# A change to a kernel

A Trainium2 kernel in raw Bass. Each change is traced through the code before it is run; then its result is given, and at the end why.

## The inputs

From the reference program:

~~~python
kernel_name = 'mk_adj_preln_d2_adj_512_ac8174'
_drawn_inputs = setup_inputs
def setup_inputs(seed: int = 0):
    np.random.seed(seed)
    _w = jnp.asarray
    def _rec_inputs():
        import jax
        import jax.numpy as jnp
        _gk = jax.random.key(seed)
        x = -0.0002928 + 1 * jax.random.normal(jax.random.fold_in(_gk, 1), (3327, 512), jnp.float32)
        _a = jax.random.bernoulli(jax.random.fold_in(_gk, 2), 0.00961827, (3327, 3327))
        _a = jnp.logical_or(_a, jnp.eye(3327, dtype=bool))
        _af = _a.astype(jnp.float32)
        adj = _af
        return x, adj
    x, adj = _rec_inputs()
    def _L0_gnn_setup():
        import jax, jax.numpy as jnp
        import numpy as np
        N = 8192
        F_IN = 512
        F_OUT = 512
        DENSITY = 0.01
        key = jax.random.key(seed)
        k_x, k_adj, k_w, k_b = jax.random.split(key, 4)
        input_features = jax.random.normal(k_x, (N, F_IN), dtype=jnp.float32)
        adj = (jax.random.uniform(k_adj, (N, N)) < DENSITY).astype(jnp.float32)
        idx = jnp.arange(N)
        adj = adj.at[idx, idx].set(1.0)
        W = jax.random.normal(k_w, (F_IN, F_OUT), dtype=jnp.float32) / np.sqrt(F_IN)
        b = jax.random.normal(k_b, (F_OUT,), dtype=jnp.float32) * 0.01
        return {'input_features': input_features, 'adj': adj, 'W': W, 'b': b}
    _L0_gnn_all = _L0_gnn_setup()
    _L0_gnn_in = {k: v for k, v in _L0_gnn_all.items() if k in ('W', 'b', )}
    del _L0_gnn_all
    def _L1_gnn_setup():
        import jax, jax.numpy as jnp
        import numpy as np
        N_HEADS = 4
        N_HIDDEN = 512
        SLOPE = 0.01
        NEG = -1000000000.0
        key = jax.random.key(seed)
        k1, k2, k3, k4 = jax.random.split(key, 4)
        N, F_IN = (8192, 512)
        h = jax.random.normal(k1, (N, F_IN), dtype=jnp.float32)
        W = jax.random.normal(k2, (F_IN, N_HIDDEN * N_HEADS), dtype=jnp.float32) * 0.05
        a = jax.random.normal(k3, (N_HEADS, 2 * N_HIDDEN, 1), dtype=jnp.float32) * 0.05
        adj_mat = jnp.where(jax.random.uniform(k4, (N, N)) < 0.01, 0.0, NEG).astype(jnp.float32)
        return {'h': h, 'adj_mat': adj_mat, 'W': W, 'a': a}
    _L1_gnn_all = _L1_gnn_setup()
    _L1_gnn_in = {k: v for k, v in _L1_gnn_all.items() if k in ('W', 'a', )}
    del _L1_gnn_all
    return {
        "x": x,
        "adj": adj,
        "L0_gnn_W": _L0_gnn_in["W"],
        "L0_gnn_b": _L0_gnn_in["b"],
        "L1_gnn_W": _L1_gnn_in["W"],
        "L1_gnn_a": _L1_gnn_in["a"],
    }
def setup_inputs(seed=0):
    import zlib
    import numpy as np
    out = dict(_drawn_inputs(seed))
    spreads = {}
    factors = {'L0_gnn_b': 6.089, 'L1_gnn_a': 5.031}
    for name, (base, spread) in spreads.items():
        noise = np.random.default_rng([zlib.crc32(name.encode()), seed]).standard_normal(out[name].shape)
        drawn = base * np.exp(spread * noise) if base else spread * noise
        out[name] = jnp.asarray(drawn.astype(out[name].dtype))
    for name, factor in factors.items():
        out[name] = (out[name] * factor).astype(out[name].dtype)
    return out
~~~

## The kernel

This version passes the check below. Parts that the changes do not touch are left out, as marked.

~~~python
from contextlib import ExitStack
import concourse.bass as bass
from concourse import mybir
F32 = mybir.dt.float32
F16 = mybir.dt.float16
ALU = mybir.AluOpType
ACT = mybir.ActivationFunctionType
AX_X = mybir.AxisListType.X
RMAX = bass.bass_isa.ReduceOp.max
N = 3327
P = 128
NT = (N + P - 1) // P
NP = NT * P
LASTP = N - (NT - 1) * P
D = 512
KT = D // P
H = 4
PAIRS = NT // 2
BW = 512
NB = (NP + BW - 1) // BW
FULL = NP // BW
LASTW = NP - FULL * BW
IT = BW // P
EPS = 1e-5
SLOPE = 0.01
HS = 2.0 ** 11
PS = 2.0 ** 15
ZS = 2.0 ** -27
WS = 2.0 ** 15
COEF = 1.0 / (ZS * HS * WS * H)
TINY = 1e-30
LOWEST = -3.0e38
ADJ_RING = 4
A_RING = 2
T_RING = 3
HL_RING = 3
def width(b):
    return BW if not isinstance(b, int) or b < FULL else LASTW
def ring_loop(eng, total, ring, body):
    for slot in range(ring):
        body(slot, slot, 0)
    with eng.Fori(1, total // ring) as turn:
        for slot in range(ring):
            body(turn * ring + slot, slot, turn)
    for slot in range(total % ring):
        body(total // ring * ring + slot, slot, total // ring)
def slot_uses(total, ring, slot):
    return total // ring + (slot < total % ring)
def gnn_kernel(nc, x, adjT, W0, b0, W1, a1, out):
    x1_dram = nc.dram_tensor("x1_dram", (NP, D), F32, kind="Internal").ap()
    rows_dram = nc.dram_tensor("rows_dram", (2 * H + 1, NP), F32, kind="Internal").ap()
    x_t = x.rearrange("(t p) d -> p t d", p=P)
    x1_t = x1_dram.rearrange("(t p) d -> p t d", p=P)
    adj_t = adjT.rearrange("(t p) i -> p t i", p=P)
    with ExitStack() as ctx:
        def sb(name, size, dt):
            return ctx.enter_context(nc.sbuf_tensor(name, [P, size], dt))
        def sem(name):
            return ctx.enter_context(nc.semaphore(name))
        h_reg = sb("h_reg", 2 * NT * D, F16)
        x_reg = sb("x_reg", NT * BW, F32)
        w_reg = sb("w_reg", 2 * KT * H * D, F16)
        ring_reg = sb("ring_reg", 8 * BW, F32)
        z_reg = sb("z_reg", 2 * KT * BW, F16)
        t_reg = sb("t_reg", 2 * T_RING * BW, F32)
        hl_reg = sb("hl_reg", HL_RING * 4 * BW, F16)
        ao_reg = sb("ao_reg", 8 * BW, F32)
        row_reg = sb("row_reg", BW, F32)
# ... lines 69 to 78 stand in the diff
        s0t = z_reg[:].bitcast(F32).rearrange("p (k i) -> p k i", k=KT)
        adj_max = ao_reg[:, 0:NP]
        adj_cnt = hl_reg[:, 0:NP]
        b0_bc = row_reg[:]
        x_ring = t_reg[:].rearrange("p (s u d) -> p s u d", s=3, u=2)
        ln1_stage = ring_reg[:].rearrange("p (s u d) -> p s u d", s=4, u=2)
        ht_ring = hl_reg[:].bitcast(F32).rearrange("p (s k i) -> p s k i", s=6, k=KT)
# ... lines 86 to 92 left out
        ident = sb("ident", P, F32)
        ones32 = sb("ones32", 1, F32)
        ones16 = sb("ones16", 1, F16)
        valid = sb("valid", NT, F32)
        invalid = sb("invalid", 1, F32)
        junk = hl_reg[:, NP:NP + 2 * BW].rearrange("p (u i) -> p u i", u=2)
        credits = sb("credits", 16, F32)
# ... lines 100 to 102 left out
        ve = sb("ve", NT, F32)
        sd = sb("sd", NT, F32)
        y0 = sb("y0", NT, F32)
        y1 = sb("y1", NT, F32)
# ... lines 107 to 113 stand in the diff
        coef0 = sb("coef0", 1, F32)
        degp = sb("degp", NT * NB, F32)
        deg = sb("deg", NT, F32)
# ... lines 117 to 128 left out
        mv3 = mv[:].rearrange("p (t c) -> p t c", c=2)
        bst3 = bst[:].rearrange("p (t c) -> p t c", c=6)
        wa3 = wa[:].rearrange("p (k r) -> p k r", k=KT)
        degp3 = degp[:].rearrange("p (t b) -> p t b", b=NB)
# ... lines 133 to 137 left out
        o_ps = ctx.enter_context(nc.psum_tensor("o_ps", [P, 3, 512], F32))
        c_ps = ctx.enter_context(nc.psum_tensor("c_ps", [P, 512], F32))
        s_var = sem("s_var")
        s_sqrt = sem("s_sqrt")
        s_ln = sem("s_ln")
        dve_step = sem("dve_step")
        steps = [0]
        def link(dve, ins):
# ... lines 146 to 260 stand in the diff
        mx_done = sem("mx_done")
        cnt_done = sem("cnt_done")
        a_ready = sem("a_ready")
        a_pe = sem("a_pe")
        a_act = sem("a_act")
# ... lines 266 to 268 left out
        cnt_sb = sem("cnt_sb")
        o0_done = sem("o0_done")
        o0_out = sem("o0_out")
        MX0 = 2 * (ADJ_RING + 1)
        with nc.Block() as block:
            @block.sync
            def _(sp):
                def load(b, p, slot, turn):
                    W = width(b)
                    g = b * PAIRS + p
                    sp.wait_ge(mx_done, MX0 + 2 * (g - back(slot, turn)) + 2)
                    sp.dma_start(adj_ring[:, slot, :, 0:W],
                                 adj_t[:, bass.ds(p * 2, 2), bass.ds(b * BW, W)]).then_inc(adj_in[slot], 16)
                def back(slot, turn):
# ... lines 283 to 303 stand in the diff
                    g = b * PAIRS + p
                    cols = bass.ds(b * BW, W)
                    dve.wait_ge(adj_in[slot], (b * slot_uses(PAIRS, ADJ_RING, slot) + turn + 1) * 16)
                    dve.wait_ge(a_pe, g + 1)
                    dve.wait_ge(a_act, g * 2 + 2)
                    for u in range(2):
                        nc.vector.tensor_scalar(a_ring[:, g % A_RING, u, 0:W], adj_ring[:, slot, u, 0:W], 0.0,
                                                valid[:, bass.ds(p * 2 + u, 1)], ALU.not_equal,
                                                ALU.mult).then_inc(a_ready, 1)
# ... lines 313 to 320 left out
                def head(b):
                    for p in range(3):
                        pair(b, p, p, 0)
                def rest(b):
                    pair(b, 3, 3, 0)
                    with dve.Fori(1, PAIRS // ADJ_RING) as turn:
                        for slot in range(ADJ_RING):
                            pair(b, turn * ADJ_RING + slot, slot, turn)
                    pair(b, PAIRS - 1, 0, PAIRS // ADJ_RING)
                def evacuate(b):
                    W = width(b)
                    n = W // P
                    dve.wait_ge(cnt_ps, b + 1)
                    nc.vector.tensor_copy(cnt_col[:, 0:n], c_ps[:, 0:n]).then_inc(cnt_sb, 1)
                    dve.wait_ge(cnt_sb, b + 2)
                    for it in range(n):
                        f = b * IT + it
                        dve.wait_ge(o0_done, f + 2)
# ... lines 339 to 353 stand in the diff
                for b in (FULL - 1, FULL):
                    rest(b)
                    if b < FULL:
                        head(b + 1)
# ... lines 358 to 373 stand in the diff
                            act.wait_ge(s0_bank, b * (KT - 1) + k + 1)
                        else:
# ... lines 376 to 389 stand in the diff
                            pe.wait_ge(s0_out, evacuated * KT + k + 1)
                        for u in range(2):
                            for s in range(2):
                                mm = nc.tensor.matmul(
                                    z_ps[:, k, 0:W], h16[:, s, p * 2 + u, k * P:(k + 1) * P],
                                    a_ring[:, g % A_RING, u, 0:W], start=first and u == 0 and s == 0,
                                    stop=last and u == 1 and s == 1)
                        if k == KT - 1:
                            mm.then_inc(a_pe, 1)
                        elif last:
                            mm.then_inc(s0_bank, 1)
                def project(b):
# ... lines 402 to 410 left out
                    for it in range(n):
                        f = b * IT + it
                        pe.wait_ge(o0_out, f + 1)
                        for k in range(KT):
                            mm = nc.tensor.matmul(o_ps[:, it % 2], s0t[:, k, it * P:(it + 1) * P], w0_sb[:, k],
                                                  start=k == 0, stop=k == KT - 1)
# ... lines 417 to 428 stand in the diff
                    pair(b, PAIRS - 1, last=True)
                    if b < FULL:
                        pair(b + 1, 0, first=True, evacuated=b)
# ... lines 432 to 434 left out
        x1_bst = sem("x1_bst")
        s_mv1 = sem("s_mv1")
# ... lines 437 to 439 left out
        st1_ready = sem("st1_ready")
        st1_split = sem("st1_split")
        hi1_done = sem("hi1_done")
        tr_ps = sem("tr_ps")
        tr_sb = sem("tr_sb")
        sd_ps = sem("sd_ps")
# ... lines 446 to 449 left out
        s_uarg = sem("s_uarg")
        s_uexp = sem("s_uexp")
        s_rows = sem("s_rows")
# ... lines 453 to 458 stand in the diff
        row_stage = row_reg[:, 0:2 * P].rearrange("p (a i) -> p a i", a=2)
        with nc.Block() as block:
            @block.sync
            def _(sp):
                def load(p, slot, turn):
                    if not (isinstance(turn, int) and turn == 0):
                        sp.wait_ge(x1_ready, p * 2 - 4)
                    sp.dma_start(x_ring[:, slot], x_t[:, bass.ds(p * 2, 2), :]).then_inc(x_in1[slot], 16)
                def store(p):
                    sp.wait_ge(x1_ready, p * 2 + 2)
                    sp.dma_start(x1_t[:, bass.ds(p * 2, 2), :], xs[:, bass.ds(p * 2, 2)]).then_inc(x1_out, 16)
# ... lines 470 to 478 left out
                sp.wait_ge(rt_sb, 2)
                rows_v = rows_dram.rearrange("r (t i) -> (r t) i", i=P)
                for a in range(2):
                    sp.dma_start(rows_v[a * RH:(a + 1) * RH, :], row_stage[0:RH, a]).then_inc(rows_out, 16)
                sp.wait_ge(rows_out, 32)
                sp.wait_ge(x1_out, 16 * PAIRS)
            @block.gpsimd
            def _(pool):
                pool.wait_ge(s_dmx, 1)
# ... lines 488 to 511 stand in the diff
                        nc.scalar.activation(vv4[:, q, h], dn3[:, h], ACT.Exp, scale=f).then_inc(s_vv, 1)
                act.wait_ge(s_uarg, 2 * H)
                nc.scalar.activation(rows[:, 0:2 * H * NT], rows[:, 0:2 * H * NT], ACT.Exp).then_inc(s_uexp, 1)
                for a in range(2):
                    act.wait_ge(rt_ps, a + 1)
                    nc.scalar.activation(row_stage[0:RH, a], o_ps[0:RH, a, 0:P], ACT.Copy).then_inc(rt_sb, 1)
            @block.tensor
            def _(pe):
                for n, (t0, t1) in enumerate(max_groups):
                    if n >= KT:
                        pe.wait_ge(mt_red, n - KT + 1)
                    for t in range(t0, t1):
                        mm = nc.tensor.transpose(z_ps[:, n % KT, (t - t0) * P:(t - t0 + 1) * P],
                                                 adj_max[:, t * P:(t + 1) * P], ident[:])
                    mm.then_inc(mt_ps, 1)
                def scores(t):
                    pe.wait_ge(tr_sb, t + 1)
                    for k in range(KT):
                        mm = nc.tensor.matmul(c_ps[:, t * 2 * H:(t + 1) * 2 * H], ht_ring[:, t % 6, k], wa3[:, k],
                                              start=k == 0, stop=k == KT - 1)
                    mm.then_inc(sd_ps, 1)
                for t in range(NT):
                    pe.wait_ge(st1_ready, t + 1)
                    if t >= 3:
                        pe.wait_ge(tr_sb, t - 2)
                    for k in range(KT):
                        mm = nc.tensor.transpose(o_ps[:, t % 3, k * P:(k + 1) * P],
                                                 ln1_stage[:, (t // 2) % 4, t % 2, k * P:(k + 1) * P], ident[:])
                    mm.then_inc(tr_ps, 1)
                    if t >= 1:
                        scores(t - 1)
                scores(NT - 1)
                pe.wait_ge(s_rows, 1)
                pe.wait_ge(tr_sb, NT)
                for a in range(2):
                    nc.tensor.transpose(o_ps[0:RH, a, 0:P], rows[:, a * RH:(a + 1) * RH],
                                        ident[:]).then_inc(rt_ps, 1)
            @block.vector
            def _(dve):
# ... lines 551 to 553 left out
                def x1_pair(p, slot, turn):
                    dve.wait_ge(x_in1[slot], (turn + 1) * 16)
                    for u in range(2):
                        t = p * 2 + u
                        nc.vector.scalar_tensor_tensor(out=xs[:, t], in0=xs[:, t], scalar=rdeg[:, bass.ds(t, 1)],
                                                       in1=x_ring[:, slot, u], op0=ALU.mult,
                                                       op1=ALU.add).then_inc(x1_ready, 1)
                    for u in range(2):
# ... lines 562 to 585 stand in the diff
                                        ALU.max).then_inc(s_dmx, 1)
                dve.wait_ge(s_dall, 1)
                for h in range(H):
                    nc.vector.tensor_scalar(dn3[:, h], sdc3[:, :, 2 * h + 1], dall[:, 2 * h + 1:2 * h + 2], None,
                                            ALU.subtract).then_inc(s_dn, 1)
                for h in range(H):
                    link(dve, nc.vector.tensor_scalar(qq[:], sdc3[:, :, 2 * h], dall[:, 2 * h + 1:2 * h + 2], None,
                                                      ALU.add))
                    link(dve, nc.vector.scalar_tensor_tensor(out=lk[:], in0=qq[:], scalar=SLOPE, in1=qq[:],
                                                             op0=ALU.mult, op1=ALU.max))
                    nc.vector.tensor_tensor(rows3[:, 2 * h], qq[:], lk[:], ALU.subtract).then_inc(s_uarg, 1)
                    nc.vector.scalar_tensor_tensor(out=rows3[:, 2 * h + 1], in0=qq[:], scalar=SLOPE, in1=lk[:],
                                                   op0=ALU.mult, op1=ALU.subtract).then_inc(s_uarg, 1)
                    dve.wait_ge(s_uarg, 2 * h + 2)
                dve.wait_ge(s_vv, 2 * H)
                link(dve, nc.vector.tensor_scalar(vv[:].rearrange("p (r t) -> p r t", t=NT)[:, :, NT - 1],
                                                  vv[:].rearrange("p (r t) -> p r t", t=NT)[:, :, NT - 1],
                                                  valid[:, NT - 1:NT], None, ALU.mult))
                dve.wait_ge(s_uexp, 1)
                nc.vector.tensor_scalar(rows[:, 0:2 * H * NT], rows[:, 0:2 * H * NT], PS, None,
                                        ALU.mult).then_inc(s_rows, 1)
# ... lines 607 to 647 left out
        def blocks(eng, body, first=0):
# ... lines 649 to 654 left out
        with nc.Block() as block:
# ... lines 656 to 710 left out
            def _(pool):
                def body(b):
                    for p in range(PAIRS):
                        pool.wait_ge(e_in[p], (b + 1) * 16)
                        pool.wait_ge(mb_in, (b + 1) * 16)
                        nc.gpsimd.tensor_tensor(ticks[:, p:p + 1], ones32[:], ones32[:], ALU.add).then_inc(e_here, 1)
                blocks(pool, body)
# ... lines 718 to 745 left out
                def evacuate(b, h):
                    W = width(b)
                    q = b * H + h
                    act.wait_ge(o_done, o_before(b, h) + 1)
                    for k in range(KT):
                        if k < KT - 1:
                            act.wait_ge(z_bank, q * (KT - 1) + k + 1)
                        else:
                            act.wait_ge(hl_free, (q + 1) * PAIRS + HL_RING)
                        nc.scalar.activation(z16[:, 0, k, 0:W], z_ps[:, k, 0:W], ACT.Copy,
                                             scale=ZS).then_inc(z_hi, 1)
# ... lines 757 to 773 left out
                def body(b):
                    for h in range(H):
                        segment(b, h)
                blocks(act, body, first=1)
            @block.vector
            def _(dve):
# ... lines 780 to 886 left out
                def body(b):
                    for h in range(H):
                        segment(b, h)
                blocks(dve, body, first=1)
            @block.tensor
            def _(pe):
                def pair(b, h, p, first=False, last=False, before=None):
# ... lines 894 to 910 left out
                def project(b, h):
# ... lines 912 to 922 left out
                    for it in range(n):
                        pe.wait_ge(o_out, o_before(b, h) + 2 + (it >= 3))
# ... lines 925 to 931 stand in the diff
                    with pe.Fori(1, PAIRS - 1) as p:
                        pair(b, h, p)
                    pair(b, h, PAIRS - 1, last=True)
# ... lines 935 to 939 left out
                def body(b):
                    for h in range(H):
                        segment(b, h)
# ... lines 943 to 966 left out
~~~

## The check

Each version is built for the chip and then run in the instruction-level simulator with its race detector on. The run must end, and the outputs must be finite and agree with the reference within bounds. A version can fail by a data race, a semaphore race, a deadlock, NaN or inf, wrong values, a read of memory that it has not written, or a refusal by the build. The simulator fills memory that was never written with NaN and refuses most reads of bytes that still belong to an earlier tile. The race detector takes semaphore waits and drains, with what follows from them, as order. Queue order serves between TensorE's matmuls and transposes, except in the row-tile case below; on another engine it does not order a compute instruction's write after an earlier compute instruction's read, whatever the distance. It also counts as data races, when nothing orders them, two engines on one PSUM bank and 32-partition quadrant, reads included; two matmuls from different row tiles of one tiling mode into one bank and quadrant; and two Pool instructions in which different Q7 cores both read or both write the same 16 partitions, the cores being counted from each operand's start partition. A wait on an engine's compute instruction covers its earlier compute instructions. Most reads of SBUF or PSUM bytes last written under another tensor's name are refused, padding included.

## Change 1, to the kernel above

~~~diff
--- before.py
+++ after.py
@@ -69,10 +69,10 @@
         h16 = h_reg[:].rearrange("p (s t d) -> p s t d", s=2, t=NT)
         xs = x_reg[:].rearrange("p (t d) -> p t d", t=NT)
         e_blk = xs
-        w16 = w_reg[:].rearrange("p (s k n) -> p s k n", s=2, k=KT)
-        w_raw = [ring_reg[:, 0:H * D], ring_reg[:, H * D:2 * H * D], z_reg[:].bitcast(F32), t_reg[:, 0:H * D]]
-        a_bc = ao_reg[:].rearrange("p (r c) -> p r c", r=2 * H)
-        ln0_stage = hl_reg[:].bitcast(F32).rearrange("p (s u d) -> p s u d", s=3, u=2)
+        w16 = w_reg[:].rearrange("p (k h s n) -> p k h s n", k=KT, h=H, s=2)
+        w_raw = w_reg[:].bitcast(F32).rearrange("p (k h n) -> p k h n", k=KT, h=H)
+        w_scaled = hl_reg[:, NP + 2 * BW:NP + 4 * BW].bitcast(F32)
+        a_bc = xs[:, 4 * IT:4 * IT + 2 * H]
         adj_ring = ring_reg[:].rearrange("p (s u i) -> p s u i", s=ADJ_RING, u=2)
         a_ring = t_reg[:, 0:2 * BW].bitcast(F16).rearrange("p (s u i) -> p s u i", s=A_RING, u=2)
         w0_sb = t_reg[:, 2 * BW:6 * BW].rearrange("p (k n) -> p k n", k=KT)
@@ -107,7 +107,7 @@
         rs = sb("rs", NT, F32)
         nb = sb("nb", NT, F32)
         wa = sb("wa", KT * 2 * H, F32)
-        wmx = sb("wmx", KT, F32)
+        wmx = ao_reg[:, 4 * BW * 2 - KT * H:]
         wmx1 = sb("wmx1", 1, F32)
         wmax = sb("wmax", 1, F32)
         wsc = sb("wsc", 1, F32)
@@ -146,115 +146,42 @@
             steps[0] += 1
             ins.then_inc(dve_step, 1)
             dve.wait_ge(dve_step, steps[0])
-        def ln_scalars(dve, layer):
-            nc.vector.tensor_scalar(ve[:], mv3[:, :, 1], EPS, None, ALU.add).then_inc(s_var, 1)
-            dve.wait_ge(s_sqrt, layer + 1)
-            link(dve, nc.vector.reciprocal(y0[:], sd[:]))
-            link(dve, nc.vector.tensor_tensor(y1[:], y0[:], y0[:], ALU.mult))
-            link(dve, nc.vector.tensor_tensor(y1[:], y1[:], ve[:], ALU.mult))
-            link(dve, nc.vector.tensor_scalar(y1[:], y1[:], -0.5, 1.5, ALU.mult, ALU.add))
-            link(dve, nc.vector.scalar_tensor_tensor(out=rs[:], in0=y1[:], scalar=HS, in1=y0[:],
+        def ln_stats(dve, t0, t1, written, count):
+            dve.wait_ge(written, t1)
+            for t in range(t0, t1):
+                nc.vector.bn_aggr(mv3[:, t], bst3[:, t]).then_inc(count, 1)
+            dve.wait_ge(count, t1)
+            nc.vector.tensor_scalar(ve[:, t0:t1], mv3[:, t0:t1, 1], EPS, None, ALU.add).then_inc(s_var, 1)
+        def ln_scalars(dve, t0, t1, group):
+            c = slice(t0, t1)
+            dve.wait_ge(s_sqrt, group + 1)
+            link(dve, nc.vector.reciprocal(y0[:, c], sd[:, c]))
+            link(dve, nc.vector.tensor_tensor(y1[:, c], y0[:, c], y0[:, c], ALU.mult))
+            link(dve, nc.vector.tensor_tensor(y1[:, c], y1[:, c], ve[:, c], ALU.mult))
+            link(dve, nc.vector.tensor_scalar(y1[:, c], y1[:, c], -0.5, 1.5, ALU.mult, ALU.add))
+            link(dve, nc.vector.scalar_tensor_tensor(out=rs[:, c], in0=y1[:, c], scalar=HS, in1=y0[:, c],
                                                      op0=ALU.mult, op1=ALU.mult))
-            nc.vector.scalar_tensor_tensor(out=nb[:], in0=mv3[:, :, 0], scalar=-1.0, in1=rs[:],
+            nc.vector.scalar_tensor_tensor(out=nb[:, c], in0=mv3[:, c, 0], scalar=-1.0, in1=rs[:, c],
                                            op0=ALU.mult, op1=ALU.mult).then_inc(s_ln, 1)
-        def ln_sqrt(act, layer):
-            act.wait_ge(s_var, layer + 1)
-            nc.scalar.activation(sd[:], ve[:], ACT.Sqrt).then_inc(s_sqrt, 1)
-        chunks = [(0, 7), (7, 14), (14, 20), (20, NT)]
-        x_in = [sem(f"x_in{c}") for c in range(len(chunks))]
+        def ln_sqrt(act, t0, t1, group):
+            act.wait_ge(s_var, group + 1)
+            nc.scalar.activation(sd[:, t0:t1], ve[:, t0:t1], ACT.Sqrt).then_inc(s_sqrt, 1)
+        groups0 = [(0, 4), (4, 10), (10, 18), (18, NT)]
+        x_in = [sem(f"x_in{c}") for c in range(len(groups0))]
         w_in = [sem(f"w_in{k}") for k in range(KT)]
         a_in = sem("a_in")
         s_bst = sem("s_bst")
         s_mv = sem("s_mv")
         s_const = sem("s_const")
         s_ident0 = sem("s_ident0")
-        stage_ready = sem("stage_ready")
-        hi_done = sem("hi_done")
-        stage_free = sem("stage_free")
+        h0_relu = sem("h0_relu")
+        h0_hi = sem("h0_hi")
+        h0_lo = sem("h0_lo")
+        s_wred = sem("s_wred")
         s_wmx = sem("s_wmx")
         s_wmax = sem("s_wmax")
-        w_scaled = sem("w_scaled")
-        w_hi = sem("w_hi")
-        s_wred = sem("s_wred")
-        with nc.Block() as block:
-            @block.sync
-            def _(sp):
-                for c, (t0, t1) in enumerate(chunks):
-                    sp.dma_start(xs[:, t0:t1, :], x_t[:, t0:t1, :]).then_inc(x_in[c], 16)
-                sp.dma_start(a_bc, a1.rearrange("h (q c) o -> (h q) (c o)", q=2)
-                             .partition_broadcast(P)).then_inc(a_in, 16)
-                for k in range(KT):
-                    sp.dma_start(w_raw[k], W1[k * P:(k + 1) * P, :]).then_inc(w_in[k], 16)
-            @block.gpsimd
-            def _(pool):
-                nc.gpsimd.memset(ident[:], 0.0).then_inc(s_ident0, 1)
-                nc.gpsimd.memset(valid[:], 1.0).then_inc(s_ident0, 1)
-                pool.wait_ge(s_ident0, 2)
-                nc.gpsimd.affine_select(out=ident[:], in_=ident[:], compare_op=ALU.not_equal, fill=1.0,
-                                        base=0, pattern=[[-1, P]], channel_multiplier=1).then_inc(s_const, 1)
-                nc.gpsimd.affine_select(out=valid[:, NT - 1:NT], in_=valid[:, NT - 1:NT],
-                                        compare_op=ALU.is_ge, fill=0.0, base=LASTP - 1, pattern=[[0, 1]],
-                                        channel_multiplier=-1).then_inc(s_const, 1)
-                pool.wait_ge(s_wmx, 1)
-                nc.gpsimd.partition_all_reduce(wmax[:], wmx1[:], P, RMAX).then_inc(s_wmax, 1)
-            @block.scalar
-            def _(act):
-                ln_sqrt(act, 0)
-                act.wait_ge(s_ln, 1)
-                with act.Fori(0, PAIRS) as p:
-                    act.wait_ge(stage_free, p + 1)
-                    for u in range(2):
-                        t = p * 2 + u
-                        nc.scalar.activation(ln0_stage[:, p % 3, u], xs[:, t], ACT.Relu, bias=nb[:, bass.ds(t, 1)],
-                                             scale=rs[:, bass.ds(t, 1)]).then_inc(stage_ready, 1)
-                for k in range(KT):
-                    act.wait_ge(w_scaled, k + 1)
-                    nc.scalar.activation(w16[:, 0, k], w_raw[k], ACT.Copy).then_inc(w_hi, 1)
-            @block.vector
-            def _(dve):
-                nc.vector.memset(ones32[:], 1.0)
-                nc.vector.memset(ones16[:], 1.0).then_inc(stage_free, 3)
-                for c, (t0, t1) in enumerate(chunks):
-                    dve.wait_ge(x_in[c], 16)
-                    with dve.Fori(t0, t1) as t:
-                        nc.vector.bn_stats(bst3[:, t], xs[:, t]).then_inc(s_bst, 1)
-                dve.wait_ge(s_bst, NT)
-                for t in range(NT):
-                    nc.vector.bn_aggr(mv3[:, t], bst3[:, t]).then_inc(s_mv, 1)
-                dve.wait_ge(s_mv, NT)
-                ln_scalars(dve, 0)
-                with dve.Fori(0, PAIRS) as p:
-                    dve.wait_ge(stage_ready, p * 2 + 2)
-                    nc.vector.tensor_scalar(h16[:, 0, bass.ds(p * 2, 2)], ln0_stage[:, p % 3], 1.0, None,
-                                            ALU.mult).then_inc(hi_done, 1)
-                    dve.wait_ge(hi_done, p + 1)
-                    nc.vector.tensor_tensor(h16[:, 1, bass.ds(p * 2, 2)], ln0_stage[:, p % 3],
-                                            h16[:, 0, bass.ds(p * 2, 2)], ALU.subtract).then_inc(stage_free, 1)
-                dve.wait_ge(s_const, 2)
-                link(dve, nc.vector.tensor_scalar(invalid[:], valid[:, NT - 1:NT], -1.0, 1.0, ALU.mult, ALU.add))
-                for k in range(KT):
-                    dve.wait_ge(w_in[k], 16)
-                    nc.vector.tensor_reduce(wmx[:, k:k + 1], w_raw[k], AX_X, ALU.max,
-                                            apply_absolute_value=True).then_inc(s_wred, 1)
-                dve.wait_ge(s_wred, KT)
-                nc.vector.tensor_reduce(wmx1[:], wmx[:], AX_X, ALU.max).then_inc(s_wmx, 1)
-                dve.wait_ge(a_in, 16)
-                for k in range(KT):
-                    for r in range(2 * H):
-                        h = r // 2
-                        link(dve, nc.vector.tensor_tensor_reduce(
-                            out=row_reg[:], in0=w_raw[k][:, h * D:(h + 1) * D], in1=a_bc[:, r], scale=1.0,
-                            scalar=0.0, op0=ALU.mult, op1=ALU.add, accum_out=wa3[:, k, r:r + 1]))
-                dve.wait_ge(s_wmax, 1)
-                link(dve, nc.vector.tensor_scalar(wmax[:], wmax[:], TINY, None, ALU.max))
-                link(dve, nc.vector.reciprocal(wsc[:], wmax[:]))
-                link(dve, nc.vector.tensor_scalar(wsc[:], wsc[:], WS, None, ALU.mult))
-                link(dve, nc.vector.tensor_scalar(coef0[:], wmax[:], COEF, None, ALU.mult))
-                for k in range(KT):
-                    nc.vector.tensor_scalar(w_raw[k], w_raw[k], wsc[:], None, ALU.mult).then_inc(w_scaled, 1)
-                for k in range(KT):
-                    dve.wait_ge(w_hi, k + 1)
-                    link(dve, nc.vector.tensor_tensor(w16[:, 1, k], w_raw[k], w16[:, 0, k], ALU.subtract))
+        s_wsc = sem("s_wsc")
+        w_step = sem("w_step")
         adj_in = [sem(f"adj_in{s}") for s in range(ADJ_RING)]
         w0_in = sem("w0_in")
         b0_in = sem("b0_in")
@@ -283,21 +210,61 @@
                     if isinstance(turn, int) and turn == 0:
                         return 1 if slot == 0 else ADJ_RING + 1
                     return ADJ_RING
-                def block_loads(b):
-                    for slot in range(ADJ_RING):
+                def block_loads(b, first=0):
+                    for slot in range(first, ADJ_RING):
                         load(b, slot, slot, 0)
                     with sp.Fori(1, PAIRS // ADJ_RING) as turn:
                         for slot in range(ADJ_RING):
                             load(b, turn * ADJ_RING + slot, slot, turn)
                     load(b, PAIRS - 1, 0, PAIRS // ADJ_RING)
+                for c, (t0, t1) in enumerate(groups0):
+                    sp.dma_start(xs[:, t0:t1, :], x_t[:, t0:t1, :]).then_inc(x_in[c], 16)
+                for slot in range(ADJ_RING):
+                    load(0, slot, slot, 0)
                 sp.dma_start(w0_sb, W0.rearrange("(k p) n -> p k n", p=P)).then_inc(w0_in, 16)
                 sp.dma_start(b0_bc, b0.partition_broadcast(P)).then_inc(b0_in, 16)
-                with sp.Fori(0, FULL) as b:
+                for k in range(KT):
+                    sp.dma_start(w_raw[:, k], W1[k * P:(k + 1) * P, :].rearrange("p (h n) -> p h n", h=H)
+                                 ).then_inc(w_in[k], 16)
+                block_loads(0, first=ADJ_RING)
+                sp.wait_ge(h0_lo, PAIRS)
+                sp.dma_start(a_bc, a1.rearrange("h (q c) o -> (h q) (c o)", q=2)
+                             .partition_broadcast(P)).then_inc(a_in, 16)
+                with sp.Fori(1, FULL) as b:
                     block_loads(b)
                 block_loads(FULL)
+            @block.gpsimd
+            def _(pool):
+                nc.gpsimd.memset(ident[:], 0.0).then_inc(s_ident0, 1)
+                nc.gpsimd.memset(valid[:], 1.0).then_inc(s_ident0, 1)
+                pool.wait_ge(s_ident0, 2)
+                nc.gpsimd.affine_select(out=ident[:], in_=ident[:], compare_op=ALU.not_equal, fill=1.0,
+                                        base=0, pattern=[[-1, P]], channel_multiplier=1).then_inc(s_const, 1)
+                nc.gpsimd.affine_select(out=valid[:, NT - 1:NT], in_=valid[:, NT - 1:NT],
+                                        compare_op=ALU.is_ge, fill=0.0, base=LASTP - 1, pattern=[[0, 1]],
+                                        channel_multiplier=-1).then_inc(s_const, 1)
+                pool.wait_ge(s_wmx, 1)
+                nc.gpsimd.partition_all_reduce(wmax[:], wmx1[:], P, RMAX).then_inc(s_wmax, 1)
+                pool.wait_ge(s_wsc, 1)
+                for n in range(KT * H):
+                    k, h = n // H, n % H
+                    if n > 0:
+                        pool.wait_ge(w_step, 3 * n)
+                    nc.gpsimd.tensor_scalar(w_scaled, w_raw[:, k, h], wsc[:], None, ALU.mult).then_inc(w_step, 1)
+                    pool.wait_ge(w_step, 3 * n + 1)
+                    nc.gpsimd.tensor_copy(w16[:, k, h, 0], w_scaled).then_inc(w_step, 1)
+                    pool.wait_ge(w_step, 3 * n + 2)
+                    nc.gpsimd.tensor_tensor(w16[:, k, h, 1], w_scaled, w16[:, k, h, 0],
+                                            ALU.subtract).then_inc(w_step, 1)
             @block.vector
             def _(dve):
-                link(dve, nc.vector.memset(adj_cnt.bitcast(F32), 0.0))
+                nc.vector.memset(ones32[:], 1.0)
+                nc.vector.memset(ones16[:], 1.0).then_inc(a_pe, A_RING)
+                nc.vector.memset(credits[:, 1:2], 0.0).then_inc(a_act, 2 * A_RING)
+                nc.vector.memset(credits[:, 3:4], 0.0).then_inc(cnt_sb, 1)
+                nc.vector.memset(credits[:, 4:5], 0.0).then_inc(o0_out, 2)
+                nc.vector.memset(credits[:, 5:6], 0.0).then_inc(o0_done, 1)
+                nc.vector.memset(adj_cnt.bitcast(F32), 0.0).then_inc(cnt_done, 1)
                 nc.vector.memset(adj_max, LOWEST).then_inc(mx_done, MX0)
                 def pair(b, p, slot, turn):
                     W = width(b)
@@ -339,15 +306,66 @@
                         nc.vector.scalar_tensor_tensor(out=xs[:, f], in0=b0_bc, scalar=cnt_col[:, it:it + 1],
                                                        in1=o_ps[:, it % 2], op0=ALU.mult,
                                                        op1=ALU.add).then_inc(o0_out, 1)
-                nc.vector.memset(credits[:, 0:1], 0.0).then_inc(a_pe, A_RING)
-                nc.vector.memset(credits[:, 1:2], 0.0).then_inc(a_act, 2 * A_RING)
-                nc.vector.memset(credits[:, 2:3], 0.0).then_inc(cnt_done, 1)
-                nc.vector.memset(credits[:, 3:4], 0.0).then_inc(cnt_sb, 1)
-                nc.vector.memset(credits[:, 4:5], 0.0).then_inc(o0_out, 2)
-                nc.vector.memset(credits[:, 5:6], 0.0).then_inc(o0_done, 1)
+                def stats(c):
+                    t0, t1 = groups0[c]
+                    dve.wait_ge(x_in[c], 16)
+                    for t in range(t0, t1):
+                        nc.vector.bn_stats(bst3[:, t], xs[:, t]).then_inc(s_bst, 1)
+                    ln_stats(dve, t0, t1, s_bst, s_mv)
+                    ln_scalars(dve, t0, t1, c)
+                def first_block(c):
+                    t0, t1 = groups0[c]
+                    for p in range(t0 // 2, t1 // 2):
+                        dve.wait_ge(h0_hi, p + 1)
+                        nc.vector.tensor_tensor(h16[:, 1, 2 * p:2 * p + 2], xs[:, 2 * p:2 * p + 2],
+                                                h16[:, 0, 2 * p:2 * p + 2], ALU.subtract).then_inc(h0_lo, 1)
+                        if p == 0:
+                            dve.wait_ge(s_const, 2)
+                        pair(0, p, p % ADJ_RING, p // ADJ_RING)
+                def w1_chunk(n):
+                    k, h = n // H, n % H
+                    if h == 0:
+                        dve.wait_ge(w_in[k], 16)
+                    nc.vector.tensor_reduce(wmx[:, n:n + 1], w_raw[:, k, h], AX_X, ALU.max,
+                                            apply_absolute_value=True).then_inc(s_wred, 1)
+                    for r in (2 * h, 2 * h + 1):
+                        link(dve, nc.vector.tensor_tensor_reduce(
+                            out=w_scaled, in0=w_raw[:, k, h], in1=a_bc[:, r], scale=1.0, scalar=0.0,
+                            op0=ALU.mult, op1=ALU.add, accum_out=wa3[:, k, r:r + 1]))
+                def w1_scale():
+                    dve.wait_ge(s_wmax, 1)
+                    link(dve, nc.vector.tensor_scalar(wmax[:], wmax[:], TINY, None, ALU.max))
+                    link(dve, nc.vector.reciprocal(wsc[:], wmax[:]))
+                    nc.vector.tensor_scalar(coef0[:], wmax[:], COEF, None, ALU.mult)
+                    link(dve, nc.vector.tensor_scalar(invalid[:], valid[:, NT - 1:NT], -1.0, 1.0, ALU.mult,
+                                                      ALU.add))
+                    nc.vector.tensor_scalar(wsc[:], wsc[:], WS, None, ALU.mult).then_inc(s_wsc, 1)
+                stats(0)
+                stats(1)
+                for c in range(len(groups0)):
+                    first_block(c)
+                    if c + 2 < len(groups0):
+                        stats(c + 2)
                 dve.wait_ge(b0_in, 16)
-                head(0)
-                with dve.Fori(0, FULL - 1) as b:
+                for p in range(3):
+                    pair(1, p, p, 0)
+                evacuate(0)
+                dve.wait_ge(a_in, 16)
+                for p in range(3, PAIRS):
+                    w1_chunk(p - 3)
+                    pair(1, p, p % ADJ_RING, p // ADJ_RING)
+                head(2)
+                evacuate(1)
+                for p in range(PAIRS - 3, KT * H):
+                    w1_chunk(p)
+                dve.wait_ge(s_wred, KT * H)
+                nc.vector.tensor_reduce(wmx1[:], wmx, AX_X, ALU.max).then_inc(s_wmx, 1)
+                for b in (2,):
+                    rest(b)
+                    head(b + 1)
+                    w1_scale()
+                    evacuate(b)
+                with dve.Fori(3, FULL - 1) as b:
                     rest(b)
                     head(b + 1)
                     evacuate(b)
@@ -358,16 +376,27 @@
                     evacuate(b)
             @block.scalar
             def _(act):
-                def block_work(b):
+                def relu(c):
+                    t0, t1 = groups0[c]
+                    act.wait_ge(s_ln, c + 1)
+                    for t in range(t0, t1):
+                        nc.scalar.activation(xs[:, t], xs[:, t], ACT.Relu, bias=nb[:, t:t + 1],
+                                             scale=rs[:, t:t + 1]).then_inc(h0_relu, 1)
+                        if t % 2:
+                            act.wait_ge(h0_relu, t + 1)
+                            nc.scalar.activation(h16[:, 0, t - 1:t + 1], xs[:, t - 1:t + 1],
+                                                 ACT.Copy).then_inc(h0_hi, 1)
+                def degrees(b, p):
                     W = width(b)
                     Wv = W if W == BW else W - (NP - N)
-                    with act.Fori(0, PAIRS) as p:
-                        g = b * PAIRS + p
-                        for u in range(2):
-                            act.wait_ge(a_ready, g * 2 + u + 1)
-                            act.wait_ge(a_act, g * 2 + u + 2 * A_RING - 1)
-                            nc.scalar.activation(junk[:, u, 0:Wv], a_ring[:, g % A_RING, u, 0:Wv], ACT.Copy,
-                                                 accum_out=degp3[:, bass.ds(p * 2 + u, 1), b]).then_inc(a_act, 1)
+                    g = b * PAIRS + p
+                    for u in range(2):
+                        act.wait_ge(a_ready, g * 2 + u + 1)
+                        act.wait_ge(a_act, g * 2 + u + 2 * A_RING - 1)
+                        nc.scalar.activation(junk[:, u, 0:Wv], a_ring[:, g % A_RING, u, 0:Wv], ACT.Copy,
+                                             accum_out=degp3[:, bass.ds(p * 2 + u, 1), b]).then_inc(a_act, 1)
+                def evacuate(b):
+                    W = width(b)
                     act.wait_ge(o0_done, b * IT + 1)
                     for k in range(KT):
                         if k < KT - 1:
@@ -376,14 +405,30 @@
                             act.wait_ge(a_pe, (b + 1) * PAIRS + A_RING)
                         nc.scalar.activation(s0t[:, k, 0:W], z_ps[:, k, 0:W], ACT.Copy,
                                              scale=1.0 / HS).then_inc(s0_out, 1)
-                with act.Fori(0, FULL) as b:
-                    block_work(b)
-                block_work(FULL)
+                for c in range(2):
+                    ln_sqrt(act, *groups0[c], c)
+                    relu(c)
+                for c, (t0, t1) in enumerate(groups0):
+                    for p in range(t0 // 2, t1 // 2):
+                        degrees(0, p)
+                    if c + 2 < len(groups0):
+                        ln_sqrt(act, *groups0[c + 2], c + 2)
+                        relu(c + 2)
+                evacuate(0)
+                with act.Fori(1, FULL) as b:
+                    with act.Fori(0, PAIRS) as p:
+                        degrees(b, p)
+                    evacuate(b)
+                with act.Fori(0, PAIRS) as p:
+                    degrees(FULL, p)
+                evacuate(FULL)
             @block.tensor
             def _(pe):
                 def pair(b, p, first=False, last=False, evacuated=None):
                     W = width(b)
                     g = b * PAIRS + p
+                    if isinstance(b, int) and b == 0:
+                        pe.wait_ge(h0_lo, p + 1)
                     pe.wait_ge(a_ready, g * 2 + 2)
                     for k in range(KT):
                         if evacuated is not None:
@@ -417,12 +462,15 @@
                         mm.then_inc(o0_done, 1)
                 pe.wait_ge(w0_in, 16)
                 pair(0, 0, first=True)
-                with pe.Fori(0, FULL - 1) as b:
+                def body(b):
                     with pe.Fori(1, PAIRS - 1) as p:
                         pair(b, p)
                     pair(b, PAIRS - 1, last=True)
                     pair(b + 1, 0, first=True, evacuated=b)
                     project(b)
+                body(0)
+                with pe.Fori(1, FULL - 1) as b:
+                    body(b)
                 for b in (FULL - 1, FULL):
                     with pe.Fori(1, PAIRS - 1) as p:
                         pair(b, p)
@@ -453,6 +501,7 @@
         rt_ps = sem("rt_ps")
         rt_sb = sem("rt_sb")
         rows_out = sem("rows_out")
+        groups1 = [(0, 6), (6, 12), (12, 20), (20, NT)]
         NR = 2 * H + 1
         RH = NR * NT // 2
         max_groups = [(t, min(t + IT, NT)) for t in range(0, NT, IT)]
@@ -488,24 +537,29 @@
                 nc.gpsimd.partition_all_reduce(dall[:], dmx[:], P, RMAX).then_inc(s_dall, 1)
             @block.scalar
             def _(act):
-                ln_sqrt(act, 1)
-                act.wait_ge(s_ln, 2)
-                def relu(t, slot):
-                    nc.scalar.activation(ln1_stage[:, slot, t % 2], xs[:, t], ACT.Relu, bias=nb[:, bass.ds(t, 1)],
-                                         scale=rs[:, bass.ds(t, 1)]).then_inc(st1_ready, 1)
-                for t in range(NT + 1):
-                    if t < NT:
+                def transposed(t):
+                    act.wait_ge(tr_ps, t + 1)
+                    if t >= 6:
+                        act.wait_ge(sd_ps, t - 5)
+                    nc.scalar.activation(ht_ring[:, t % 6], o_ps[:, t % 3]
+                                         .rearrange("p (k i) -> p k i", k=KT), ACT.Copy).then_inc(tr_sb, 1)
+                for c, (t0, t1) in enumerate(groups1):
+                    ln_sqrt(act, t0, t1, len(groups0) + c)
+                    act.wait_ge(s_ln, len(groups0) + c + 1)
+                    for t in range(t0, t1):
                         p = t // 2
                         if t % 2 == 0 and p >= 4:
                             act.wait_ge(st1_split, p - 3)
                             act.wait_ge(tr_ps, 2 * (p - 3))
-                        relu(t, p % 4)
-                    if t > 0:
-                        act.wait_ge(tr_ps, t)
-                        if t > 6:
-                            act.wait_ge(sd_ps, t - 6)
-                        nc.scalar.activation(ht_ring[:, (t - 1) % 6], o_ps[:, (t - 1) % 3]
-                                             .rearrange("p (k i) -> p k i", k=KT), ACT.Copy).then_inc(tr_sb, 1)
+                        nc.scalar.activation(ln1_stage[:, p % 4, t % 2], xs[:, t], ACT.Relu, bias=nb[:, t:t + 1],
+                                             scale=rs[:, t:t + 1]).then_inc(st1_ready, 1)
+                        if t % 2:
+                            act.wait_ge(st1_ready, t + 1)
+                            nc.scalar.activation(h16[:, 0, t - 1:t + 1], ln1_stage[:, p % 4],
+                                                 ACT.Copy).then_inc(hi1_done, 1)
+                        if t > 0:
+                            transposed(t - 1)
+                transposed(NT - 1)
                 for h in range(H):
                     act.wait_ge(s_dn, h + 1)
                     for q, f in ((0, 1.0), (1, SLOPE)):
@@ -562,24 +616,25 @@
                         t = p * 2 + u
                         dve.wait_ge(x1_ready, t + 1)
                         nc.vector.bn_stats(bst3[:, t], xs[:, t]).then_inc(x1_bst, 1)
-                ring_loop(dve, PAIRS, 3, x1_pair)
-                dve.wait_ge(x1_bst, NT)
-                for t in range(NT):
-                    nc.vector.bn_aggr(mv3[:, t], bst3[:, t]).then_inc(s_mv1, 1)
-                dve.wait_ge(s_mv1, NT)
-                ln_scalars(dve, 1)
+                def split(c):
+                    t0, t1 = groups1[c]
+                    for p in range(t0 // 2, t1 // 2):
+                        dve.wait_ge(hi1_done, p + 1)
+                        nc.vector.tensor_tensor(h16[:, 1, 2 * p:2 * p + 2], ln1_stage[:, p % 4],
+                                                h16[:, 0, 2 * p:2 * p + 2], ALU.subtract).then_inc(st1_split, 1)
+                for c, (t0, t1) in enumerate(groups1):
+                    for p in range(t0 // 2, t1 // 2):
+                        x1_pair(p, p % 3, p // 3)
+                    ln_stats(dve, t0, t1, x1_bst, s_mv1)
+                    if c > 0:
+                        split(c - 1)
+                    ln_scalars(dve, t0, t1, len(groups0) + c)
                 for n, (t0, t1) in enumerate(max_groups):
                     dve.wait_ge(mt_ps, n + 1)
                     nc.vector.tensor_reduce(rows3[:, 2 * H, t0:t1],
                                             z_ps[:, n % KT, 0:(t1 - t0) * P].rearrange("p (t i) -> p t i", i=P),
                                             AX_X, ALU.max).then_inc(mt_red, 1)
-                with dve.Fori(0, PAIRS) as p:
-                    dve.wait_ge(st1_ready, p * 2 + 2)
-                    nc.vector.tensor_scalar(h16[:, 0, bass.ds(p * 2, 2)], ln1_stage[:, p % 4], 1.0, None,
-                                            ALU.mult).then_inc(hi1_done, 1)
-                    dve.wait_ge(hi1_done, p + 1)
-                    nc.vector.tensor_tensor(h16[:, 1, bass.ds(p * 2, 2)], ln1_stage[:, p % 4],
-                                            h16[:, 0, bass.ds(p * 2, 2)], ALU.subtract).then_inc(st1_split, 1)
+                split(len(groups1) - 1)
                 dve.wait_ge(sd_ps, NT)
                 link(dve, nc.vector.tensor_scalar(sdc, c_ps[:, 0:NT * 2 * H], 1.0 / HS, None, ALU.mult))
                 nc.vector.tensor_reduce(dmx[:], sdc.rearrange("p (t r) -> p r t", r=2 * H), AX_X,
@@ -925,7 +980,7 @@
                         for k in range(KT):
                             for m, (zs, ws) in enumerate(((0, 0), (0, 1), (1, 0))):
                                 mm = nc.tensor.matmul(o_ps[:, it % 3], z16[:, zs, k, it * P:(it + 1) * P],
-                                                      w16[:, ws, k, h * D:(h + 1) * D], start=k == 0 and m == 0,
+                                                      w16[:, k, h, ws], start=k == 0 and m == 0,
                                                       stop=k == KT - 1 and m == 2)
                         mm.then_inc(o_done, 1)
                 def segment(b, h):
~~~

### Trace

1. The diff in order.
- Views: `w16` and `w_raw` both lie over `w_reg`. `w_scaled` is `hl_reg` columns 4352 to 5375. `a_bc` is `xs` tiles 16 to 23. `wmx` is the last 16 columns of `ao_reg`.
- LayerNorm helpers go by tile group, with `s_var`, `s_sqrt` and `s_ln` counted per group.
- The old first block is gone; its work moves into the adjacency block.
- SP: x, four adjacency pairs, W0, b0 and W1 loads, then `a_bc` after `h0_lo`. Pool: constants and the W1 split with `w_step`.
- DVE: credits, `stats`, `first_block`, `w1_chunk`, `w1_scale`. ACT: `relu`, `degrees`, `evacuate`. PE: a wait on `h0_lo` for block 0.
- Next block: `groups1`. ACT does relu, hi copy and `transposed` per group. DVE does x1 pairs, stats, `split` and scalars per group, then the max loop.
- The projection reads `w16[:, k, h, ws]`.

2. Sizes. N = 3327 gives NT = 26, NP = 3328, PAIRS = 13, NB = 7, FULL = 6. `hl_reg` has 6144 f16 columns: `adj_cnt` 0 to 3327, `junk` 3328 to 4351, `w_scaled` 4352 to 5375, which are 512 floats. `adj_max` ends at 3327 of `ao_reg`, and `wmx` takes 4080 to 4095. These views do not overlap.

3. Does the in-place W1 split destroy its source? One (k,h) chunk is 2048 bytes under both views. Pool writes `w_scaled` from `w_raw`, waits `3 * n + 1`, then overwrites with the hi half, waits `3 * n + 2`, and writes the lo half. Chunk n+1 waits `3 * n` with its own n, so all three steps of the previous chunk are complete. DVE's readers are linked or counted by `s_wred`, and Pool starts after `s_wsc`. The source is consumed before it is overwritten.

4. Is `a_bc` overwritten early, or does it overwrite live x? SP waits `h0_lo` at 13, by which time relu, hi copy and subtraction of every tile are complete. `evacuate(b)` writes tiles 4b to 4b+3, so tile 16 is first written by `evacuate(4)`. The chunks end before `rest(2)`, and each reduction is followed by its `link` wait. `evacuate(0)` writes tiles 0 to 3 after PE's `o0_done`, and PE had waited every `h0_lo`. Ordered both ways.

5. First block progress. `stats(0)` waits `s_bst` 4, `s_mv` 4, `s_sqrt` 1; ACT's `ln_sqrt` group 0 waits `s_var` 1. `relu(0)` waits nothing from DVE after `s_ln` 1, so `stats(1)` gets `s_sqrt` 2. Pairs 0 and 1 have credits `a_pe` 2 and `a_act` 4. `stats(2)` needs `s_sqrt` 3, which ACT gives after `degrees(0, 0)` and `degrees(0, 1)`, both ready. Pair 2 waits `a_pe` 3 and `a_act` 6, met by PE's pair 0 and ACT's pair 0. `stats(3)` needs ACT past pairs 2 to 4, already published by `first_block(1)`. The last group, pairs 9 to 12, follows `relu(3)`. This chain moves.

6. Adjacency loads and block change. For g = 0 the load wait is 10 + 2(0−1) + 2 = 10, the memset's credit. For p = 4 it is 12, after pair 0. For g = 13 it is 36, after pair 12. `pair(1, 2)` has g = 15 and waits `a_pe` 16 = 2 + 14, so PE has done `pair(1, 0)`; that needs ACT's `evacuate(0)`, which waits `a_pe` 15 and `o0_done` 1, both reachable. DVE then runs chunks 0 to 9 beside pairs 3 to 12 and chunks 10 to 15 after `evacuate(1)`, 16 in all, matching `s_wred` 16. Blocks 3 and 4 run in the loop, then 5 and 6. Counts agree.

7. Next block: semaphore bases. Group c of the second LayerNorm waits `s_var`, `s_sqrt` and `s_ln` at 4 + c + 1, and the first block leaves each at 4. The bases are right.

8. Next block: who waits for whom? PE begins with the max transposes over `max_groups`, range(0, 26, 4), which is 7 groups. For n = 0 to 3 there is no `mt_red` wait. For n = 4: `pe.wait_ge(mt_red, n - KT + 1)`, that is `mt_red` ≥ 1. Only after all seven does PE reach the loop with `pe.wait_ge(st1_ready, t + 1)` and `mm.then_inc(tr_ps, 1)`.

9. Where does DVE raise `mt_red`? In `for n, (t0, t1) in enumerate(max_groups)`, which stands after the whole `groups1` loop. DVE must therefore first finish c = 0 to 3, including `split(0)` to `split(2)` and four `ln_scalars`. Formerly ACT was needed before the max loop only for one `ln_sqrt`, and the split came after it.

10. Does DVE finish that loop while PE stands at n = 4? At c = 0: pairs 0 to 2, stats, `ln_scalars` with `s_sqrt` 5, which ACT gives at once. At c = 1: pairs 3 to 5, stats, then `split(0)`, waiting `hi1_done` 1, 2, 3 for p = 0, 1, 2.

11. ACT at c = 0: t = 0 writes relu, no `transposed`. t = 1 writes relu, waits `st1_ready` 2, issues the hi copy (`hi1_done` = 1), then `transposed(0)` executes `act.wait_ge(tr_ps, t + 1)`, `tr_ps` ≥ 1. PE has not left the max loop, so `tr_ps` is 0. ACT stops there and cannot reach t = 3, whose hi copy would make `hi1_done` 2.

12. The cycle: DVE does `split(0)` p = 0 and waits `hi1_done` 2 from ACT; ACT waits `tr_ps` 1 from PE; PE waits `mt_red` 1 from DVE. Could another line raise one of these? The printed increments of `mt_red`, `tr_ps` and `hi1_done` are one site each. The left-out lines 551 to 553 stand before `x1_pair` and would have to reduce a max group there, while the printed loop already reduces all seven. Without `split`, DVE would still stop at `ln_scalars(1)`, since ACT's `ln_sqrt` for group 1 follows its group 0 tiles.

13. The projection slice `w16[:, k, h, ws]` is 512 columns, the same shape as before.

14. Weighing. The rebuilt first block shows no unordered access on the printed lines. The second block closes a three-engine wait cycle from program order alone, on every schedule. The run is forecast to stop there without ending.

Verdict before the run: it deadlocks (chance of passing: 3 in 100).

### Result

The version deadlocked.

~~~text
DeadlockException: Deadlock detected!
simulate(): machine quiescent with 65 timeline(s) still parked — deadlock:
  core 0 I-15768: parked on SemWait { wait: SyncWait { sync_type: semaphore, id: 145, ant_name: Some("x1_ready"), wait_mode: sem_ge_reg, wait_value: None, wait_reg: Some("SP_tmp_3780") }, receive_overhead_ns: 0 }
  core 0 I-3886: parked on SemWait { wait: SyncWait { sync_type: semaphore, id: 157, ant_name: Some("s_dmx"), wait_mode: sem_ge_imm, wait_value: Some(1), wait_reg: None }, receive_overhead_ns: 35 }
  core 0 I-3897: parked on SemWait { wait: SyncWait { sync_type: semaphore, id: 154, ant_name: Some("tr_ps"), wait_mode: sem_ge_imm, wait_value: Some(1), wait_reg: None }, receive_overhead_ns: 8 }
[cut]
~~~

## Trying a fix

Step 12 found this cycle. I-3897 parked on `tr_ps` ≥ 1 is its ACT side; the `s_dmx` and `x1_ready` waits are downstream, and the rest is cut. PE must give `tr_ps` before it needs `mt_red`; moving its max loop last keeps DVE's grouped order.

~~~diff
--- before.py
+++ after.py
@@ -572,11 +572,4 @@
             @block.tensor
             def _(pe):
-                for n, (t0, t1) in enumerate(max_groups):
-                    if n >= KT:
-                        pe.wait_ge(mt_red, n - KT + 1)
-                    for t in range(t0, t1):
-                        mm = nc.tensor.transpose(z_ps[:, n % KT, (t - t0) * P:(t - t0 + 1) * P],
-                                                 adj_max[:, t * P:(t + 1) * P], ident[:])
-                    mm.then_inc(mt_ps, 1)
                 def scores(t):
                     pe.wait_ge(tr_sb, t + 1)
@@ -596,4 +589,11 @@
                         scores(t - 1)
                 scores(NT - 1)
+                for n, (t0, t1) in enumerate(max_groups):
+                    if n >= KT:
+                        pe.wait_ge(mt_red, n - KT + 1)
+                    for t in range(t0, t1):
+                        mm = nc.tensor.transpose(z_ps[:, n % KT, (t - t0) * P:(t - t0 + 1) * P],
+                                                 adj_max[:, t * P:(t + 1) * P], ident[:])
+                    mm.then_inc(mt_ps, 1)
                 pe.wait_ge(s_rows, 1)
                 pe.wait_ge(tr_sb, NT)
~~~

PE's tile loop no longer needs `mt_red`. `split(0)` to `split(2)` publish 10 pairs, while ACT's last pair asks `st1_split` 9, so ACT and PE finish all 26 tiles before DVE's max loop needs `mt_ps`. `split(3)` follows and blocks neither. `z_ps` keeps its waits and has no other printed user here. The remaining risk is a race or wrong value in the rebuilt first block or left-out lines that the deadlock hid. Chance of passing: 80 in 100.

The patched version passed the check.

The pass confirms that the wait cycle is gone and that no second fault stops the check; the patched version was not run on a chip. The patch cures the fault; it also puts max groups 0 to 3, which need no `mt_red`, behind PE's tile loop. The try's "before DVE's max loop needs `mt_ps`" is wrong as a statement of time: DVE can reach that wait while ACT and PE still work on tiles, and it then stands there until PE has finished them. ACT and PE need nothing from DVE after its last `ln_scalars` to finish the tiles. "PE must give `tr_ps` before it needs `mt_red`" is too strong: by the printed lines, DVE's max loop could instead stand before its `groups1` loop, which was not run.

## Why change 1 failed

The deciding rule is in the code: each engine runs its stream in order and semaphores alone release it. Before the change, DVE's max loop stood before its split and needed ACT only for one `ln_sqrt`, which ACT gave before its tiles, so `mt_red` never depended on `tr_ps`. A chip would hang too (not run): the Trainium skill's page on debugging hangs lists unsatisfiable semaphore waits as a cause.

The trace in hindsight. Steps 8 to 12 decided it, and they hold: the parked `tr_ps` wait confirms step 11.

Recounted: seven groups from range(0, 26, 4), `hi1_done` 1 after t = 1, `wmx` at 4080 to 4095, `a_pe` 16 for g = 15.

Step 6 rested on left-out lines for how often a pair raises `mx_done`. Step 12 set aside the left-out lines before `x1_pair` by inference. The three printed waits stand in the second block, and the pass of the patched version shows that both blocks run to their end.

To carry over. When work is moved across waits in an engine's stream, take each wait that can block, find the increment that releases it, and follow the waits that stand before that increment in its own engine's stream. A chain that comes back to its start is a deadlock. A ring that needs its consumer after KT groups is such a wait: here it stood ahead of the tile loop on PE, while the consumer's increments stood behind a pipeline that needed that tile loop.
